# A change to a kernel

A Trainium2 kernel in Tile. Each change is traced through the code before it is run; then its result is given, and at the end why.

## The inputs

From the reference program:

~~~python
kernel_name = 'mk_recurrent_d1_jaxref_r4_dee1c3'
_drawn_inputs = setup_inputs
def setup_inputs(seed: int=0):
    np.random.seed(seed)
    _w = jnp.asarray
    def _L0_attn_setup():
        import jax, jax.numpy as jnp
        import numpy as np
        B, S, H = (4, 512, 512)
        key = jax.random.key(seed)
        k1, k2, k3 = jax.random.split(key, 3)
        xav_qkv = float(np.sqrt(6.0 / (H + 3 * H)))
        xav_out = float(np.sqrt(6.0 / (H + H)))
        return {'hidden_states': jax.random.normal(k1, (B, S, H), dtype=jnp.float32), 'w_qkv': jax.random.uniform(k2, (3 * H, H), minval=-xav_qkv, maxval=xav_qkv, dtype=jnp.float32), 'b_qkv': jnp.zeros((3 * H,), dtype=jnp.float32), 'w_out': jax.random.uniform(k3, (H, H), minval=-xav_out, maxval=xav_out, dtype=jnp.float32), 'b_out': jnp.zeros((H,), dtype=jnp.float32)}
    _L0_attn_in = _L0_attn_setup()
    def _L0_ffn_setup():
        import jax, jax.numpy as jnp
        import numpy as np
        TOP_K = 2
        EPS = 1e-06
        key = jax.random.key(seed)
        ks = jax.random.split(key, 5)
        B, S, D, E = (4, 512, 512, 8)
        sd = 1.0 / np.sqrt(D)
        return {'x': jax.random.normal(ks[0], (B, S, D), jnp.float32), 'router_w': jax.random.normal(ks[1], (D, E), jnp.float32) * sd, 'router_b': jnp.zeros((E,), jnp.float32), 'expert_w': jax.random.normal(ks[2], (E, D, D), jnp.float32) * sd, 'expert_b': jnp.zeros((E, D), jnp.float32), 'proj_w': jax.random.normal(ks[3], (D, D), jnp.float32) * sd, 'proj_b': jnp.zeros((D,), jnp.float32), 'norm_w': jnp.ones((D,), jnp.float32)}
    _L0_ffn_in = _L0_ffn_setup()
    _d = {'L0_attn_hidden_states': _L0_attn_in['hidden_states'], 'L0_attn_w_qkv': _L0_attn_in['w_qkv'], 'L0_attn_b_qkv': _L0_attn_in['b_qkv'], 'L0_attn_w_out': _L0_attn_in['w_out'], 'L0_attn_b_out': _L0_attn_in['b_out'], 'L0_ffn_router_w': _L0_ffn_in['router_w'], 'L0_ffn_router_b': _L0_ffn_in['router_b'], 'L0_ffn_expert_w': _L0_ffn_in['expert_w'], 'L0_ffn_expert_b': _L0_ffn_in['expert_b'], 'L0_ffn_proj_w': _L0_ffn_in['proj_w'], 'L0_ffn_proj_b': _L0_ffn_in['proj_b'], 'L0_ffn_norm_w': _L0_ffn_in['norm_w']}
    _x0 = _d['L0_attn_hidden_states']
    _d['L0_attn_hidden_states'] = jax.random.normal(jax.random.fold_in(jax.random.key(seed), 1), (2, 1024, 512), dtype=_x0.dtype)
    del _x0
    return _d
def setup_inputs(seed=0):
    import zlib
    import numpy as np
    out = dict(_drawn_inputs(seed))
    spreads = {'L0_attn_b_qkv': (0.0, 0.1),
     'L0_attn_b_out': (0.0, 0.1),
     'L0_ffn_router_b': (0.0, 0.446),
     'L0_ffn_expert_b': (0.0, 0.8),
     'L0_ffn_proj_b': (0.0, 0.387),
     'L0_ffn_norm_w': (1.0, 0.2)}
    factors = {}
    for name, (base, spread) in spreads.items():
        noise = np.random.default_rng([zlib.crc32(name.encode()), seed]).standard_normal(out[name].shape)
        drawn = base * np.exp(spread * noise) if base else spread * noise
        out[name] = jnp.asarray(drawn.astype(out[name].dtype))
    for name, factor in factors.items():
        out[name] = (out[name] * factor).astype(out[name].dtype)
    return out
~~~

## The kernel

This version passes the check below.

~~~python
import math
from contextlib import ExitStack
import concourse.bass as bass
import concourse.tile as tile
from concourse import mybir
from concourse.bass import ds, ts
from concourse.masks import make_identity
from concourse._compat import with_exitstack
FP = mybir.dt.float32
BF = mybir.dt.bfloat16
I32 = mybir.dt.int32
AF = mybir.ActivationFunctionType
ALU = mybir.AluOpType
AX = mybir.AxisListType
ENG = mybir.EngineType
PSUM = bass.MemoryType.PSUM
DRAM = bass.MemoryType.DRAM
P = 128
LN_EPS = 1e-5
RMS_EPS = 1e-6
LOWEST = -3.0e38
@with_exitstack
def kernel_body(
    ctx: ExitStack,
    tc: tile.TileContext,
    hidden: bass.AP,
    w_qkvT: bass.AP,
    b_qkv: bass.AP,
    w_outT: bass.AP,
    b_out: bass.AP,
    router_w: bass.AP,
    router_b: bass.AP,
    expert_w: bass.AP,
    expert_b: bass.AP,
    proj_w: bass.AP,
    proj_b: bass.AP,
    norm_w: bass.AP,
    out: bass.AP,
):
    nc = tc.nc
    B, S, H = hidden.shape
    E = router_w.shape[1]
    KC = H // P
    NTOK = B * S
    NT = NTOK // P
    ST = S // P
    G = 4
    SH = S // 512
    NS = 2 * NT + E - 1
    NSP = NS + 1
    scale = 1.0 / math.sqrt(H)
    x_d = hidden.rearrange("b (t p) h -> p (b t) h", p=P)
    out_d = out.rearrange("b (t p) h -> p (b t) h", p=P)
    const = ctx.enter_context(tc.tile_pool(name="const", bufs=1))
    keep = ctx.enter_context(tc.tile_pool(name="keep", bufs=1))
    dram = ctx.enter_context(tc.tile_pool(name="dram", bufs=1, space=DRAM))
    ps_big = ctx.enter_context(tc.tile_pool(name="ps_big", bufs=2, space=PSUM))
    ps_mm = ctx.enter_context(tc.tile_pool(name="ps_mm", bufs=4, space=PSUM))
    def pool(name, bufs=1, side="left"):
        guard = tc.tile_pool(name=name, bufs=bufs, side=side, reuse_waits="tile")
        return guard, guard.__enter__()
    def close(guard):
        guard.__exit__(None, None, None)
    free = set()
    def traced():
        return nc.cur_bb.bb.instructions
    def keep_order():
        last = {}
        for ins in traced():
            if ins.name in free:
                continue
            if ins.engine in last:
                tc.add_manual_dep(
                    ins,
                    last[ins.engine],
                    mybir.DependencyInfo(
                        mybir.DependencyClass.NoSync, mybir.DependencyReason.DATA
                    ),
                    reason="written order",
                )
            last[ins.engine] = ins.name
    pe, dve, act, gps, sp = nc.tensor, nc.vector, nc.scalar, nc.gpsimd, nc.sync
    QP = P // 4
    def put(d, rows):
        sp.dma_start(d.rearrange("q p f -> p q f"), rows.rearrange("p (q f) -> p q f", q=4))
    def take(z, d):
        sp.dma_start(z.rearrange("p i f -> p (i f)"), d.rearrange("q (a i) f -> (q a) (i f)", i=4))
    def turn(dst, z, order="(a i)"):
        dve.transpose(
            dst.rearrange(f"p j {order} -> p i j a", a=QP),
            z.rearrange("p i (j b) -> p i j b", b=QP),
        )
    def spread(eng, z, rows):
        for q in range(4):
            eng.dma_start(
                z[ts(q, QP)], rows[:, ts(q, P)].rearrange("(i a) f -> a i f", a=QP)
            )
    def turn_w(dst, z):
        for r in range(KC):
            dve.transpose(
                dst[:, :, ts(r, P)].rearrange("p j (i a) -> p i j a", a=QP),
                z[:, ts(r, 4), :].rearrange("p i (j b) -> p i j b", b=QP),
            )
    def in_turn(a):
        return a.rearrange("p (q j b) -> p j q b", q=4, b=QP)
    def own(a):
        return a.rearrange("p (j q b) -> p j q b", q=4, b=QP)
    xnT = [keep.tile([P, KC, S], FP, tag=f"xnT{b}", name=f"xnT{b}") for b in range(B)]
    vo = [keep.tile([P, ST, H], FP, tag=f"vo{b}", name=f"vo{b}") for b in range(B)]
    wqk = keep.tile([P, KC, H], FP, name="wqk")
    PW = 2 * P
    NPB = ST // 2
    qT = keep.tile([P, NPB, KC, PW], FP, name="qT")
    wqkT = qT.rearrange("p k c f -> p (k c f)").rearrange("p (n f) -> p n f", f=H)
    xn_d = dram.tile([NTOK, H], FP, name="xn_d")
    ho_d = dram.tile([NS * P, H], FP, name="ho_d")
    raw_guard, raw = pool("raw", side="right")
    ln_guard, ln = pool("ln")
    E1 = E + 1
    HH = H // 2
    rwvo = ln.tile([P, KC, H + E1], FP, name="rwvo")
    rw = rwvo[:, :, HH : HH + E1]
    halves = ((0, HH), (HH + E1, HH))
    x = {}
    def load_x(t):
        x[t] = ln.tile([P, H], FP, tag="x", name=f"x{t}", bufs=8)
        sp.dma_start(x[t], x_d[:, t, :])
    wv_in = raw.tile([P, KC, H], FP, name="wv_in")
    wZ = [raw.tile([P, H // QP, P], FP, tag=f"wZ{i}", name=f"wZ{i}") for i in range(2)]
    wo = raw.tile([P, KC, H], FP, name="wo")
    bqkv = const.tile([P, 3, KC], FP, name="bqkv")
    bqk = const.tile([P, 2, KC], FP, name="bqk")
    def load_wv(c):
        sp.dma_start(wv_in[:, c, :], w_qkvT[ts(c, P), ts(2, H)])
    def load_wo(n):
        sp.dma_start(
            wo[:, :, ts(n, HH)], w_outT[:, ts(n, HH)].rearrange("(c p) h -> p c h", p=P)
        )
    act.dma_start(bqkv, b_qkv.rearrange("p (i c) -> p i c", i=3))
    act.dma_start(rw[:, :, 0:E], router_w.rearrange("(c p) e -> p c e", p=P))
    load_wv(0)
    load_wo(0)
    for c in range(1, KC):
        load_wv(c)
    for t in range(2):
        load_x(t)
    load_wo(1)
    spread(sp, wZ[0], w_qkvT[:, ts(0, H)])
    for t in range(2, 8):
        load_x(t)
    ident = const.tile([P, P], FP, name="ident")
    make_identity(nc, ident)
    for q in range(4):
        for j in range(KC):
            gps.tensor_copy(bqk[ts(q, QP), :, j], bqkv[ts(j, QP), 0:2, q])
    ln_eps = const.tile([P, 1], FP, name="ln_eps")
    gps.memset(ln_eps, LN_EPS)
    rms_eps = const.tile([P, 1], FP, name="rms_eps")
    gps.memset(rms_eps, RMS_EPS)
    order = const.tile([P, E], FP, name="order")
    for e in range(E):
        gps.memset(order[:, e : e + 1], float(E - e))
    ones = const.tile([P, P], FP, name="ones")
    gps.memset(ones, 1.0)
    rb = const.tile([P, E1], FP, name="rb")
    gps.dma_start(rb[:, 0:E], router_b.partition_broadcast(P))
    bo = const.tile([P, H], FP, name="bo")
    mv = const.tile([P, NT, 2], FP, name="mv")
    std = const.tile([P, NT], FP, name="std")
    rstd = const.tile([P, NT], FP, name="rstd")
    shift = const.tile([P, NT], FP, name="shift")
    lg1 = const.tile([P, NT, E1], FP, name="lg1")
    lg = lg1[:, :, 0:E]
    ssq = const.tile([P, NT], FP, name="ssq")
    rms = const.tile([P, NT], FP, name="rms")
    rrms = const.tile([P, NT], FP, name="rrms")
    u = const.tile([P, KC], FP, name="u")
    csc = const.tile([P, NT], FP, name="csc")
    wp = const.tile([P, 2, 2, NT], FP, name="wp")
    wgt, pos = wp[:, 0], wp[:, 1]
    tok = const.tile([P, NSP], I32, name="tok")
    wgt_m = const.tile([P, 2, NT], FP, name="wgt_m")
    posi_m = const.tile([P, 2, NT], I32, name="posi_m")
    esl = const.tile([P, NSP], I32, name="esl")
    upper = const.tile([P, P], FP, name="upper")
    gps.memset(upper, 1.0)
    gps.affine_select(
        out=upper, in_=upper, pattern=[[1, P]], base=0, channel_multiplier=-1,
        compare_op=ALU.is_gt, fill=0.0,
    )
    iota = const.tile([P, P], FP, name="iota")
    gps.iota(
        iota, [[1, P]], base=0, channel_multiplier=0, allow_small_or_imprecise_dtypes=True
    )
    mixed = const.tile([P, QP, 4], FP, name="mixed")
    gps.iota(
        mixed, [[1, QP], [QP, 4]], base=0, channel_multiplier=0,
        allow_small_or_imprecise_dtypes=True,
    )
    number = const.tile([P, 1], FP, name="number")
    gps.iota(
        number, [[0, 1]], base=0, channel_multiplier=1, allow_small_or_imprecise_dtypes=True
    )
    mix = const.tile([P, P], FP, name="mix")
    gps.tensor_scalar(mix, mixed.rearrange("p a i -> p (a i)"), number, None, ALU.is_equal)
    tpart = const.tile([P, 2, NT, 2], FP, name="tpart")
    gps.iota(
        tpart[:, :, :, 0], [[0, 2], [1, NT]], base=0, channel_multiplier=0,
        allow_small_or_imprecise_dtypes=True,
    )
    gps.iota(
        tpart[:, :, :, 1], [[0, 2], [0, NT]], base=0, channel_multiplier=1,
        allow_small_or_imprecise_dtypes=True,
    )
    carry = const.tile([P, E, NT], FP, name="carry")
    gps.memset(carry, 1.0)
    gps.memset(carry[:, :, 0:1], 0.0)
    def weighted(w_, bias, name):
        s_ = raw.tile([P, H], FP, tag="s", name=name, bufs=3)
        for c in range(KC):
            b_ = bias[:, c : c + 1]
            if c:
                dve.scalar_tensor_tensor(s_, w_[:, c, :], b_, s_, ALU.mult, ALU.add)
            else:
                dve.tensor_scalar(s_, w_[:, c, :], b_, None, ALU.mult)
        return s_
    def columns(s_, name):
        ps = ps_mm.tile([P, 512], FP, tag="mm", name=name)
        for c in range(KC):
            pe.matmul(
                ps[:, c : c + 1], lhsT=s_[:, ts(c, P)], rhs=ones[:, 0:1], start=True, stop=True
            )
        return ps[:, 0:KC]
    DIRECT = 4
    def norm(g):
        gs = ts(g, 2)
        two = (2 * g, 2 * g + 1)
        for t in two:
            st = ln.tile([P, 6], FP, tag="bnst", name=f"bnst{t}", bufs=4)
            dve.bn_stats(st, x[t])
            dve.bn_aggr(mv[:, t, :], st)
        act.activation(
            std[:, gs], mv[:, gs, 1:2].rearrange("p t o -> p (t o)"), AF.Sqrt, bias=ln_eps
        )
        dve.reciprocal(rstd[:, gs], std[:, gs])
        dve.scalar_tensor_tensor(
            shift[:, gs], mv[:, gs, 0:1].rearrange("p t o -> p (t o)"), -1.0, rstd[:, gs],
            ALU.mult, ALU.mult,
        )
        for t in two:
            scaled = dict(bias=shift[:, t : t + 1], scale=rstd[:, t : t + 1])
            if t < DIRECT:
                xw[t] = raw.tile([P, H], FP, tag="xw", name=f"xw{t}", bufs=DIRECT)
                act.activation(xw[t], x[t], AF.Identity, **scaled)
            xn_[t] = ln.tile([P, H], FP, tag="xn", name=f"xn{t}", bufs=5)
            act.activation(in_turn(xn_[t]), own(x[t]), AF.Identity, **scaled)
        if two[0] >= DIRECT:
            for t in two:
                xs[t] = dram.tile([4, P, P], FP, tag="xn_s", name=f"xn_s{t}", bufs=6)
                put(xs[t], xn_[t])
        for t in two:
            if t + 8 < NT:
                load_x(t + 8)
        for t in two:
            sp.dma_start(xn_d[ts(t, P), :], xn_[t])
        if two[0] >= DIRECT:
            for t in two:
                xz[t] = ln.tile([P, 4, P], FP, tag="xz", name=f"xz{t}", bufs=6)
                take(xz[t], xs.pop(t))
    xs, xz, xn_, xw = {}, {}, {}, {}
    def turn_x(t):
        dst = xnT[t // ST][:, :, ts(t % ST, P)]
        if t >= DIRECT:
            turn(dst, xz.pop(t))
            return
        ps = ps_mm.tile([P, 512], FP, tag="mm", name=f"xt{t}").rearrange(
            "p (j f) -> p j f", j=KC
        )
        for j in range(KC):
            pe.transpose(ps[:, j, :], xw[t][:, ts(j, P)], ident)
        dve.tensor_copy(dst, ps)
    wvT = {}
    def turn_wv(c):
        ps = ps_mm.tile([P, 512], FP, tag="mm", name=f"wvt{c}").rearrange(
            "p (o f) -> p o f", o=KC
        )
        for oc in range(KC):
            pe.transpose(ps[:, oc, :], wv_in[:, c, ts(oc, P)], ident)
        wvT[c] = raw.tile([P, KC, P], FP, name=f"wvT{c}")
        dve.tensor_copy(wvT[c], ps)
    def product_vo(n, hc):
        at_, size = halves[n]
        ps = ps_mm.tile([P, 512], FP, tag="mm", name=f"pvo{hc}_{n}")
        for c in range(KC):
            pe.matmul(
                ps[:, :size],
                lhsT=wvT[hc][:, c, :],
                rhs=wo[:, c, ts(n, HH)],
                start=(c == 0),
                stop=(c == KC - 1),
            )
        act.copy(rwvo[:, hc, at_ : at_ + size], ps[:, :size])
    turn_wv(0)
    turn_wv(1)
    for hc in range(KC):
        product_vo(0, hc)
        if hc + 2 < KC:
            turn_wv(hc + 2)
        if hc == 2:
            norm(0)
    turn_w(wqkT[:, 0:KC], wZ[0])
    product_vo(1, 0)
    norm(1)
    bb = raw.tile([P, KC], FP, name="bb")
    dve.tensor_tensor(bb, bqkv[:, 0, :], bqkv[:, 1, :], ALU.mult)
    product_vo(1, 1)
    sq_ = weighted(wqkT[:, 0:KC], bqk[:, 1], "sq")
    product_vo(1, 2)
    norm(2)
    product_vo(1, 3)
    pbb = ps_mm.tile([P, 512], FP, tag="mm", name="pbb")
    pe.matmul(pbb[:, 0:KC], lhsT=ones, rhs=bb, start=True, stop=True)
    dve.tensor_reduce(rb[:, E:E1], pbb[:, 0:KC], AX.X, ALU.add)
    turn_x(0)
    turn_x(1)
    dve.tensor_copy(rw[:, :, E], columns(sq_, "pw"))
    for t in range(NT):
        if t % 2 == 0 and t + 6 < NT:
            norm(t // 2 + 3)
        if t + 2 < NT:
            turn_x(t + 2)
        pv = ps_big.tile([P, 2, 512], FP, tag="big", name=f"pv{t}")
        for n, cols in enumerate((ds(0, HH + E1), ds(HH + E1, HH))):
            for c in range(KC):
                pe.matmul(
                    pv[:, n, : HH + E1 * (1 - n)],
                    lhsT=xnT[t // ST][:, c, ts(t % ST, P)],
                    rhs=rwvo[:, c, cols],
                    start=(c == 0),
                    stop=(c == KC - 1),
                )
        dst = vo[t // ST][:, t % ST, :].rearrange("p (n f) -> p n f", n=2)
        act.copy(dst, pv[:, :, 0:HH])
        dve.tensor_tensor(lg1[:, t, :], pv[:, 0, HH : HH + E1], rb, ALU.add)
        if t == 1:
            spread(sp, wZ[1], w_qkvT[:, ts(1, H)])
        if t == 2:
            gps.dma_start(bo, b_out.partition_broadcast(P))
        if t == 4:
            turn_w(wqkT[:, KC:], wZ[1])
        if t == 6:
            sk_ = weighted(wqkT[:, KC:], bqk[:, 0], "sk")
        if t == 8:
            vb = weighted(wo, bqkv[:, 2], "vb")
        if t == 9:
            dve.tensor_copy(u, columns(sk_, "pu"))
        if t == 11:
            pvb = ps_mm.tile([P, 512], FP, tag="mm", name="pvb")
            pe.matmul(pvb, lhsT=ones, rhs=vb, start=True, stop=True)
            dve.tensor_tensor(bo, pvb, bo, ALU.add)
            close(raw_guard)
            ew_guard, ewp = pool("ew", side="right")
            ew = ewp.tile([P, E, KC, H], FP, name="ew")
        if t == 12:
            for e in range(E):
                sp.dma_start(ew[:, e], expert_w[e].rearrange("(c p) f -> p c f", p=P))
    close(ln_guard)
    eb_guard, ebp = pool("eb", side="right")
    eb = ebp.tile([P, E, H], FP, name="eb")
    sp.dma_start(eb, expert_b.partition_broadcast(P))
    def queries(oc):
        ps = ps_big.tile([P, SH, 512], FP, tag="big", name=f"pq{oc}")
        for half in range(SH):
            for c in range(KC):
                pe.matmul(
                    ps[:, half, :],
                    lhsT=wqk[:, c, ts(oc, P)],
                    rhs=xnT[0][:, c, ts(half, 512)],
                    start=(c == 0),
                    stop=(c == KC - 1),
                )
        act.activation(
            qT[:, :, oc, :],
            ps.rearrange("p a (k f) -> p (a k) f", f=PW),
            AF.Identity,
            bias=u[:, oc : oc + 1],
        )
    def queries_of(k):
        for oc in range(KC):
            ps = ps_mm.tile([P, 512], FP, tag="mm", name=f"pr{k}_{oc}")
            for c in range(KC):
                pe.matmul(
                    ps[:, :PW],
                    lhsT=wqk[:, c, ts(oc, P)],
                    rhs=xnT[1][:, c, ts(k, PW)],
                    start=(c == 0),
                    stop=(c == KC - 1),
                )
            act.activation(qT[:, k, oc, :], ps[:, :PW], AF.Identity, bias=u[:, oc : oc + 1])
    def product(hc):
        ps = ps_mm.tile([P, 512], FP, tag="mm", name=f"pqk{hc}")
        for c in range(KC):
            pe.matmul(
                ps,
                lhsT=wqkT[:, c, ts(hc, P)],
                rhs=wqkT[:, KC + c, :],
                start=(c == 0),
                stop=(c == KC - 1),
            )
        act.copy(wqk[:, hc, :], ps)
    rt_guard, rt = pool("rt")
    def bc(a):
        return a.unsqueeze(2).to_broadcast([P, NT, E])
    hot = rt.tile([P, 2, NT, E], FP, name="hot")
    def first_max(src, n):
        m = rt.tile([P, NT], FP, name=f"m{n}")
        dve.tensor_reduce(m, src, AX.X, ALU.max)
        key = rt.tile([P, NT, E], FP, name=f"key{n}")
        dve.tensor_tensor(key, src, bc(m), ALU.is_equal)
        dve.tensor_tensor(
            key, key, order.unsqueeze(1).to_broadcast([P, NT, E]), ALU.mult
        )
        km = rt.tile([P, NT], FP, name=f"km{n}")
        dve.tensor_reduce(km, key, AX.X, ALU.max)
        dve.tensor_tensor(hot[:, n], key, bc(km), ALU.is_equal)
        return m
    m1 = first_max(lg, 0)
    rest = rt.tile([P, NT, E], FP, name="rest")
    dve.scalar_tensor_tensor(rest, hot[:, 0], LOWEST, lg, ALU.mult, ALU.add)
    m2 = first_max(rest, 1)
    ex = rt.tile([P, NT], FP, name="ex")
    dve.tensor_tensor(ex, m2, m1, ALU.subtract)
    act.activation(ex, ex, AF.Exp)
    both = rt.tile([P, E, NT], FP, name="both")
    dve.tensor_tensor(both.rearrange("p e t -> p t e"), hot[:, 0], hot[:, 1], ALU.add)
    upto = rt.tile([P, E, NT], FP, name="upto")
    def flat(a):
        return a.rearrange("p a b -> p (a b)")
    dve.tensor_tensor_scan(flat(upto), flat(carry), flat(both), 0.0, ALU.mult, ALU.add)
    before = rt.tile([P, E, NT], FP, name="before")
    dve.tensor_tensor(before, upto, both, ALU.subtract)
    product(0)
    product(1)
    pk = ps_mm.tile([P, 512], FP, tag="mm", name="pk")
    pe.matmul(pk[:, 0:E], lhsT=ones, rhs=upto[:, :, NT - 1], start=True, stop=True)
    pr_ = ps_mm.tile([P, 512], FP, tag="mm", name="prank")
    pe.matmul(pr_[:, : E * NT], lhsT=upper, rhs=flat(both), start=True, stop=False)
    pe.matmul(pr_[:, : E * NT], lhsT=ones, rhs=flat(before), start=False, stop=True)
    cnt = rt.tile([P, E], I32, name="cnt")
    dve.tensor_scalar(cnt, pk[:, 0:E], float(P - 1), None, ALU.add)
    dve.tensor_scalar(cnt, cnt, 7, None, ALU.logical_shift_right)
    nsl = rt.tile([P, E], FP, name="nsl")
    dve.tensor_copy(nsl, cnt)
    end = rt.tile([P, E], FP, name="end")
    dve.tensor_tensor_scan(end, ones[:, 0:E], nsl, 0.0, ALU.mult, ALU.add)
    first = rt.tile([P, E], FP, name="first")
    dve.tensor_tensor(first, end, nsl, ALU.subtract)
    dve.tensor_scalar(first, first, float(P), None, ALU.mult)
    row = rt.tile([P, E, NT], FP, name="row")
    dve.tensor_tensor(
        row,
        pr_[:, : E * NT].rearrange("p (e t) -> p e t", e=E),
        first.unsqueeze(2).to_broadcast([P, E, NT]),
        ALU.add,
    )
    for n in range(2):
        dve.tensor_tensor(
            hot[:, n], hot[:, n], row.rearrange("p e t -> p t e"), ALU.mult
        )
    dve.tensor_reduce(pos, hot, AX.X, ALU.add)
    loi = rt.tile([P, 2, NT], I32, name="loi")
    dve.tensor_copy(loi, pos)
    dve.tensor_scalar(loi, loi, P - 1, None, ALU.bitwise_and)
    lo = rt.tile([P, 2, NT], FP, name="lo")
    dve.tensor_copy(lo, loi)
    hi = rt.tile([P, 2, NT], FP, name="hi")
    dve.tensor_tensor(hi, pos, lo, ALU.subtract)
    dve.tensor_scalar(hi, hi, 1.0 / P, None, ALU.mult)
    tsel = rt.tile([P, 2 * NT, 2, NSP], BF, name="tsel")
    hsel = rt.tile([P, 2 * NT, NSP], BF, name="hsel")
    dve.tensor_tensor(
        hsel,
        iota[:, 0:NSP].unsqueeze(1).to_broadcast([P, 2 * NT, NSP]),
        flat(hi).unsqueeze(2).to_broadcast([P, 2 * NT, NSP]),
        ALU.is_equal,
    )
    tp = tpart.rearrange("p n t k -> p (n t) k")
    for k in range(2):
        dve.tensor_tensor(
            tsel[:, :, k, :],
            hsel,
            tp[:, :, k].unsqueeze(2).to_broadcast([P, 2 * NT, NSP]),
            ALU.mult,
        )
    product(2)
    product(3)
    queries(0)
    pt_ = ps_mm.tile([P, 512], FP, tag="mm", name="ptok")
    LG = 8
    for g in range(2 * NT // LG):
        lsel = rt.tile([P, LG, P], BF, tag="lsel", name=f"lsel{g}", bufs=4)
        dve.tensor_tensor(
            lsel,
            mixed.rearrange("p a i -> p (a i)").unsqueeze(1).to_broadcast([P, LG, P]),
            flat(lo)[:, ts(g, LG)].unsqueeze(2).to_broadcast([P, LG, P]),
            ALU.is_equal,
        )
        for j in range(LG):
            i = g * LG + j
            pe.matmul(
                pt_[:, : 2 * NSP],
                lhsT=lsel[:, j, :],
                rhs=tsel[:, i].rearrange("p k s -> p (k s)"),
                start=(i == 0),
                stop=(i == 2 * NT - 1),
            )
    tk = rt.tile([P, 2, NSP], FP, name="tk")
    dve.tensor_copy(tk.rearrange("p k s -> p (k s)"), pt_[:, : 2 * NSP])
    dve.scalar_tensor_tensor(
        tok, tk[:, 0, :], float(P), tk[:, 1, :], ALU.mult, ALU.add
    )
    past = rt.tile([P, NSP, E], FP, name="past")
    dve.tensor_tensor(
        past,
        iota[:, 0:NSP].unsqueeze(2).to_broadcast([P, NSP, E]),
        end.unsqueeze(1).to_broadcast([P, NSP, E]),
        ALU.is_ge,
    )
    npast = rt.tile([P, NSP], FP, name="npast")
    dve.tensor_reduce(npast, past, AX.X, ALU.add)
    dve.tensor_scalar(esl, npast, float(E - 1), None, ALU.min)
    den2 = rt.tile([P, NT], FP, name="den2")
    dve.tensor_scalar(den2, ex, 1.0, None, ALU.add)
    dve.reciprocal(wgt[:, 0], den2)
    dve.tensor_tensor(wgt[:, 1], ex, wgt[:, 0], ALU.mult)
    dve.tensor_scalar(csc, lg1[:, :, E], scale, None, ALU.mult)
    close(rt_guard)
    queries(1)
    pm = ps_mm.tile([P, 512], FP, tag="mm", name="pm")
    pe.matmul(
        pm[:, : 4 * NT], lhsT=mix, rhs=wp.rearrange("p k n t -> p (k n t)"), start=True, stop=True
    )
    pm_ = pm[:, : 4 * NT].rearrange("p (k n t) -> p k n t", k=2, n=2)
    dve.tensor_copy(wgt_m, pm_[:, 0])
    dve.tensor_copy(posi_m, pm_[:, 1])
    for oc in range(2, KC):
        queries(oc)
    pw_guard, pwp = pool("pw")
    pw = pwp.tile([P, KC, H], FP, name="pw")
    mo_guard, mo = pool("mo", bufs=3)
    LR = 8
    regs, xg, xs, sz, gT = {}, {}, {}, {}, {}
    def expert_of(s):
        if s % LR == 0:
            n = min(LR, NS - s)
            was = len(traced())
            _, got = nc.values_load_multi_w_load_instructions(
                esl[0:1, s : s + n],
                engines=(ENG.PE, ENG.DVE),
                min_val=0,
                max_val=E - 1,
                skip_runtime_bounds_check_because="a count of comparisons, held below E",
            )
            regs.update({s + i: r for i, r in enumerate(got)})
            free.update(ins.name for ins in traced()[was:])
        return regs.pop(s)
    def gather(s):
        xg[s] = mo.tile([P, H], FP, tag="xg", name=f"xg{s}")
        gps.indirect_dma_start(
            out=xg[s],
            out_offset=None,
            in_=xn_d,
            in_offset=bass.IndirectOffsetOnAxis(ap=tok[:, s : s + 1], axis=0),
        )
    def put_s(s):
        xs[s] = dram.tile([4, P, P], FP, tag="xs", name=f"xs{s}", bufs=4)
        put(xs[s], xg.pop(s))
    def take_s(s):
        sz[s] = mo.tile([P, 4, P], FP, tag="sz", name=f"sz{s}")
        take(sz[s], xs.pop(s))
    def turn_s(s):
        gT[s] = mo.tile([P, KC, P], FP, tag="gT", name=f"gT{s}", bufs=2)
        turn(gT[s], sz.pop(s), "(i a)")
    def expert(s):
        r = expert_of(s)
        ph = ps_mm.tile([P, 512], FP, tag="mm", name=f"ph{s}")
        g_ = gT.pop(s)
        for c in range(KC):
            pe.matmul(
                ph,
                lhsT=g_[:, c, :],
                rhs=ew[:, ds(r, 1), c, :].rearrange("p e f -> p (e f)"),
                start=(c == 0),
                stop=(c == KC - 1),
            )
        h = mo.tile([P, H], FP, tag="h", name=f"h{s}")
        dve.tensor_tensor(
            h, ph, eb[:, ds(r, 1), :].rearrange("p e f -> p (e f)"), ALU.add
        )
        act.activation(h, h, AF.Silu)
        act.dma_start(ho_d[ts(s, P), :], h)
    steps = ((gather, 4), (put_s, 3), (take_s, 2), (turn_s, 1), (expert, 0))
    def pipeline(steps, i, n):
        for step, lead in steps:
            if 0 <= i + lead < n:
                step(i + lead)
    for s in range(-steps[0][1], NS):
        pipeline(steps, s, NS)
        if s == LR:
            for q in range(4):
                sp.dma_start(
                    pw[ts(q, QP)], proj_w[ts(q, P), :].rearrange("(j b) f -> b j f", b=QP)
                )
    close(mo_guard)
    close(eb_guard)
    close(ew_guard)
    KH = KC // 2
    NP = NT // 2
    at_guard, at = pool("at", bufs=2)
    cm_guard, cm = pool("cm", bufs=2)
    pb = cm.tile([P, H], FP, name="pb", bufs=1)
    nw = cm.tile([P, H], FP, name="nw", bufs=1)
    hg, cs, cz, ct, xr, y = {}, {}, {}, {}, {}, {}
    ps_, pz, pT, den, rden, base = {}, {}, {}, {}, {}, {}
    sw, tw = {}, {}
    def left(k):
        a_ = qT[:, k % NPB]
        return [a_[:, ds(h * KH, KH), ts(i, P)] for i in range(2) for h in range(2)]
    def right(b):
        return [xnT[b][:, ds(h * KH, KH), ts(n, 512)] for h in range(2) for n in range(2)]
    def sum_left(k):
        a11, a12, a21, a22 = left(k)
        w_ = at.tile([P, 3, KH, P], FP, tag="sw", name=f"sw{k}")
        s2, s3, s4 = (w_[:, i] for i in range(3))
        gps.tensor_tensor(s3, a11, a21, ALU.subtract)
        gps.tensor_tensor(a21, a21, a22, ALU.add)
        gps.tensor_tensor(s2, a21, a11, ALU.subtract)
        gps.tensor_tensor(s4, a12, s2, ALU.subtract)
        sw[k] = a21, s2, s3, s4
    def sum_right(b):
        b11, b12, b21, b22 = right(b)
        w_ = at.tile([P, 3, KH, 512], FP, tag="tw", name=f"tw{b}", bufs=1)
        t2, t3, t4 = (w_[:, i] for i in range(3))
        dve.tensor_tensor(t3, b22, b12, ALU.subtract)
        dve.tensor_tensor(b12, b12, b11, ALU.subtract)
        dve.tensor_tensor(t2, b22, b12, ALU.subtract)
        dve.tensor_tensor(t4, b21, t2, ALU.subtract)
        tw[b] = b12, t2, t3, t4
    def fetch(t):
        hg[t] = []
        for n in range(2):
            g_ = cm.tile([P, H], FP, tag=f"hg{n}", name=f"hg{n}_{t}")
            gps.indirect_dma_start(
                out=g_,
                out_offset=None,
                in_=ho_d,
                in_offset=bass.IndirectOffsetOnAxis(ap=posi_m[:, n, t : t + 1], axis=0),
            )
            hg[t].append(g_)
    def combine(t):
        a_, b_ = hg.pop(t)
        act.activation(a_, a_, AF.Copy, scale=wgt_m[:, 0, t : t + 1])
        cb = cm.tile([P, H], FP, tag="cb", name=f"cb{t}")
        dve.scalar_tensor_tensor(cb, b_, wgt_m[:, 1, t : t + 1], a_, ALU.mult, ALU.add)
        cs[t] = dram.tile([4, P, P], FP, tag="cs", name=f"cs{t}", bufs=4)
        put(cs[t], cb)
    def take_c(t):
        cz[t] = cm.tile([P, 4, P], FP, tag="cz", name=f"cz{t}")
        take(cz[t], cs.pop(t))
        xr[t] = cm.tile([P, H], FP, tag="xr", name=f"xr{t}")
        sp.dma_start(xr[t], xn_d[ts(t, P), :])
    def turn_c(t):
        ct[t] = cm.tile([P, KC, P], FP, tag="ct", name=f"ct{t}")
        turn(ct[t], cz.pop(t), "(i a)")
        gps.tensor_tensor(in_turn(xr[t]), in_turn(xr[t]), own(pb), ALU.add)
    def project(t):
        po = ps_mm.tile([P, 512], FP, tag="mm", name=f"po{t}")
        c_ = ct.pop(t)
        for c in range(KC):
            pe.matmul(
                po, lhsT=c_[:, c, :], rhs=pw[:, c, :], start=(c == 0), stop=(c == KC - 1)
            )
        y[t] = cm.tile([P, H], FP, tag="y", name=f"y{t}", bufs=4)
        dve.tensor_tensor(own(y[t]), own(po), in_turn(xr.pop(t)), ALU.add)
        act.activation(po, y[t], AF.Square, accum_out=ssq[:, t : t + 1])
    def gates(ts_):
        g_ = ds(ts_[0], len(ts_))
        act.activation(rms[:, g_], ssq[:, g_], AF.Sqrt, bias=rms_eps, scale=1.0 / H)
        dve.reciprocal(rrms[:, g_], rms[:, g_])
        for t in ts_:
            base[t] = cm.tile([P, H], FP, tag="base", name=f"base{t}", bufs=4)
            sp.dma_start(base[t], x_d[:, t, :])
            dve.scalar_tensor_tensor(y[t], y[t], rrms[:, t : t + 1], nw, ALU.mult, ALU.mult)
            act.activation(y[t], y[t], AF.Silu)
            bg = cm.tile([P, H], FP, tag="bg", name=f"bg{t}", bufs=1)
            gps.tensor_tensor(bg, bo, y[t], ALU.mult)
            gps.tensor_tensor(base[t], base[t], bg, ALU.add)
    def softmax(t, sc):
        nm = at.tile([P, 1], FP, tag="nm", name=f"nm{t}")
        dve.tensor_reduce(nm, sc, AX.X, ALU.max)
        ct_ = csc[:, t : t + 1]
        dve.tensor_scalar(nm, nm, -scale, ct_, ALU.mult, ALU.subtract)
        dve.tensor_tensor(nm, nm, ct_, ALU.add)
        pr = at.tile([P, S], FP, tag="pr", name=f"pr{t}")
        den[t] = at.tile([P, 1], FP, tag="den", name=f"den{t}", bufs=4)
        act.activation(in_turn(pr), own(sc), AF.Exp, bias=nm, scale=scale, accum_out=den[t])
        ps_[t] = dram.tile([4, P, 2 * P], FP, tag="ps", name=f"ps{t}", bufs=4)
        put(ps_[t], pr)
    def inverse(t):
        rden[t] = at.tile([P, 1], FP, tag="rden", name=f"rden{t}", bufs=4)
        dve.reciprocal(rden[t], den.pop(t))
    def scores(t):
        sc = ps_big.tile([P, SH, 512], FP, tag="big", name=f"sc{t}")
        for half in range(SH):
            for c in range(KC):
                pe.matmul(
                    sc[:, half, :],
                    lhsT=qT[:, t // 2 % NPB, c, ts(t % 2, P)],
                    rhs=xnT[t // ST][:, c, ts(half, 512)],
                    start=(c == 0),
                    stop=(c == KC - 1),
                )
        softmax(t, sc.rearrange("p a f -> p (a f)"))
        inverse(t)
    def pair_scores(k):
        a11, a12, a21, a22 = left(k)
        b11, b12, b21, b22 = right(k // NPB)
        (s1, s2, s3, s4), (t1, t2, t3, t4) = sw.pop(k), tw[k // NPB]
        sc = at.tile([P, 2, 2, 512], FP, tag="sc", name=f"sc{k}", bufs=1)
        c11, c12, c21, c22 = (sc[:, i, n] for i in range(2) for n in range(2))
        banks = []
        def times(l_, r_):
            if not banks:
                big = ps_big.tile([P, 2, 512], FP, tag="big", name=f"pp{k}")
                banks.extend((big[:, 0], big[:, 1]))
            ps = banks.pop(0)
            for c in range(KH):
                pe.matmul(
                    ps, lhsT=l_[:, c, :], rhs=r_[:, c, :], start=(c == 0), stop=(c == KH - 1)
                )
            return ps
        def plus(dst, ps, other):
            dve.tensor_tensor(dst, ps, other, ALU.add)
        act.copy(c11, times(a11, b11))
        yield
        plus(c12, times(s2, t2), c11)
        yield
        plus(c21, times(s3, t3), c12)
        yield
        p5 = times(s1, t1)
        plus(c22, p5, c21)
        plus(c12, p5, c12)
        yield
        plus(c21, times(a22, t4), c21)
        yield
        p3 = times(s4, b22)
        softmax(2 * k + 1, sc[:, 1].rearrange("p n f -> p (n f)"))
        plus(c12, p3, c12)
        yield
        plus(c11, times(a12, b21), c11)
        softmax(2 * k, sc[:, 0].rearrange("p n f -> p (n f)"))
        yield
    def take_p(t):
        pz[t] = at.tile([P, 4, 2 * P], FP, tag="pz", name=f"pz{t}")
        take(pz[t], ps_.pop(t))
    def turn_p(t):
        pT[t] = at.tile([P, ST, P], FP, tag="pT", name=f"pT{t}")
        turn(pT[t], pz.pop(t))
    def attend(t, widths):
        b, qt = divmod(t, ST)
        p_, g_, x_, r_ = pT.pop(t), y.pop(t), base.pop(t), rden.pop(t)
        o = at.tile([P, H], FP, tag="o", name=f"o{t}")
        at_ = 0
        for w_ in widths:
            cols = ds(at_, w_)
            po = ps_mm.tile([P, 512], FP, tag="mm", name=f"so{t}_{at_}")
            for kt in range(ST):
                pe.matmul(
                    po[:, :w_],
                    lhsT=p_[:, kt, :],
                    rhs=vo[b][:, kt, cols],
                    start=(kt == 0),
                    stop=(kt == ST - 1),
                )
            o_ = o[:, cols]
            dve.scalar_tensor_tensor(o_, po[:, :w_], r_, g_[:, cols], ALU.mult, ALU.mult)
            dve.tensor_tensor(o_, o_, x_[:, cols], ALU.add)
            sp.dma_start(out_d[:, t, cols], o_)
            at_ += w_
    def both_of(step, k):
        if k < NP:
            for t in (2 * k, 2 * k + 1):
                step(t)
    both_of(fetch, 0)
    sum_left(1)
    scores(0)
    both_of(combine, 0)
    both_of(fetch, 1)
    take_p(0)
    scores(1)
    both_of(take_c, 0)
    sp.dma_start(pb, proj_b.partition_broadcast(P))
    take_p(1)
    sum_right(0)
    queries_of(0)
    for k in range(NP):
        more = k + 1 < NP
        if more:
            n = pair_scores(k + 1)
            if k:
                both_of(turn_c, k + 1)
            next(n)
            next(n)
            next(n)
            turn_p(2 * k)
            next(n)
            if k == 0:
                both_of(turn_c, 0)
                both_of(combine, 1)
            next(n)
            turn_p(2 * k + 1)
            next(n)
            next(n)
            if k == 0:
                both_of(take_c, 1)
                queries_of(1)
                both_of(project, 0)
                sp.dma_start(nw, norm_w.partition_broadcast(P))
                both_of(inverse, 1)
                gates((0, 1))
                both_of(turn_c, 1)
                both_of(fetch, 2)
                both_of(project, 1)
                gates((2, 3))
                both_of(combine, 2)
            else:
                if k + 1 < NPB:
                    queries_of(k + 1)
                both_of(combine, k + 2)
                both_of(project, k + 1)
                both_of(inverse, k + 1)
                gates((2 * k + 2, 2 * k + 3))
            both_of(take_c, k + 2)
            both_of(take_p, k + 1)
            if k + 2 == NPB:
                sum_right(1)
            if k + 2 < NP:
                sum_left(k + 2)
        else:
            both_of(turn_p, k)
        attend(2 * k, (H,))
        attend(2 * k + 1, (H,) if more else (HH, P, P))
        both_of(fetch, k + 3)
    for guard in (cm_guard, at_guard, pw_guard):
        close(guard)
    keep_order()
_INS = [
    "L0_attn_hidden_states",
    "L0_attn_w_qkv",
    "L0_attn_b_qkv",
    "L0_attn_w_out",
    "L0_attn_b_out",
    "L0_ffn_router_w",
    "L0_ffn_router_b",
    "L0_ffn_expert_w",
    "L0_ffn_expert_b",
    "L0_ffn_proj_w",
    "L0_ffn_proj_b",
    "L0_ffn_norm_w",
]
def kernel(**inputs):
    import numpy as _np
    import concourse.bacc as _bacc
    import concourse.tile as _tile
    from concourse import mybir as _mybir
    from concourse.bass_utils import run_bass_kernel_spmd as _run
    laid = {n: _np.asarray(inputs[n]) for n in _INS}
    laid["L0_attn_w_qkv"] = laid["L0_attn_w_qkv"].T
    laid["L0_attn_w_out"] = laid["L0_attn_w_out"].T
    laid["L0_attn_b_qkv"] = laid["L0_attn_b_qkv"].reshape(-1, 128).T
    nc = _bacc.Bacc("TRN2", target_bir_lowering=False, num_devices=1)
    arrays, args = {}, []
    for name in _INS:
        a = _np.ascontiguousarray(laid[name])
        arrays[f"in_{name}_dram"] = a
        args.append(
            nc.dram_tensor(
                f"in_{name}_dram", a.shape, _mybir.dt.from_np(a.dtype), kind="ExternalInput"
            ).ap()
        )
    shape = inputs["L0_attn_hidden_states"].shape
    args.append(
        nc.dram_tensor(
            "out_0_dram", shape, _mybir.dt.from_np(_np.dtype("float32")), kind="ExternalOutput"
        ).ap()
    )
    with _tile.TileContext(nc) as tc:
        kernel_body(tc, *args)
    r = _run(nc, [arrays], core_ids=[0])
    return r.results[0]["out_0_dram"]
~~~

## The check

Each version is built for the chip and then run in the instruction-level simulator with its race detector on. The run must end, and the outputs must be finite and agree with the reference within bounds. A version can fail by a data race, a semaphore race, a deadlock, NaN or inf, wrong values, a read of memory that it has not written, or a refusal by the build. The simulator fills memory that was never written with NaN and refuses most reads of bytes that still belong to an earlier tile. Tile gives a tile its slot at its first write; tiles of one tag take their slots in the order in which the code first writes them, while other ready work may be reordered; a deadlock over slots is found when the kernel is built.

## Change 1, to the kernel above

~~~diff
--- before.py
+++ after.py
@@ -54,11 +54,11 @@
     const = ctx.enter_context(tc.tile_pool(name="const", bufs=1))
     keep = ctx.enter_context(tc.tile_pool(name="keep", bufs=1))
     dram = ctx.enter_context(tc.tile_pool(name="dram", bufs=1, space=DRAM))
-    ps_big = ctx.enter_context(tc.tile_pool(name="ps_big", bufs=2, space=PSUM))
     ps_mm = ctx.enter_context(tc.tile_pool(name="ps_mm", bufs=4, space=PSUM))
-    def pool(name, bufs=1, side="left"):
-        guard = tc.tile_pool(name=name, bufs=bufs, side=side, reuse_waits="tile")
+    def pool(name, bufs=1, side="left", **where):
+        guard = tc.tile_pool(name=name, bufs=bufs, side=side, reuse_waits="tile", **where)
         return guard, guard.__enter__()
+    ps_guard, ps_big = pool("ps_big", bufs=2, space=PSUM)
     def close(guard):
         guard.__exit__(None, None, None)
     free = set()
@@ -385,9 +385,9 @@
             AF.Identity,
             bias=u[:, oc : oc + 1],
         )
-    def queries_of(k):
+    def queries_of(k, bank):
         for oc in range(KC):
-            ps = ps_mm.tile([P, 512], FP, tag="mm", name=f"pr{k}_{oc}")
+            ps = bank(f"pr{k}_{oc}")
             for c in range(KC):
                 pe.matmul(
                     ps[:, :PW],
@@ -667,11 +667,13 @@
     def take_c(t):
         cz[t] = cm.tile([P, 4, P], FP, tag="cz", name=f"cz{t}")
         take(cz[t], cs.pop(t))
+    def fetch_x(t):
         xr[t] = cm.tile([P, H], FP, tag="xr", name=f"xr{t}")
         sp.dma_start(xr[t], xn_d[ts(t, P), :])
     def turn_c(t):
         ct[t] = cm.tile([P, KC, P], FP, tag="ct", name=f"ct{t}")
         turn(ct[t], cz.pop(t), "(i a)")
+    def add_b(t):
         gps.tensor_tensor(in_turn(xr[t]), in_turn(xr[t]), own(pb), ALU.add)
     def project(t):
         po = ps_mm.tile([P, 512], FP, tag="mm", name=f"po{t}")
@@ -721,19 +723,14 @@
                     stop=(c == KC - 1),
                 )
         softmax(t, sc.rearrange("p a f -> p (a f)"))
-        inverse(t)
     def pair_scores(k):
         a11, a12, a21, a22 = left(k)
         b11, b12, b21, b22 = right(k // NPB)
         (s1, s2, s3, s4), (t1, t2, t3, t4) = sw.pop(k), tw[k // NPB]
         sc = at.tile([P, 2, 2, 512], FP, tag="sc", name=f"sc{k}", bufs=1)
         c11, c12, c21, c22 = (sc[:, i, n] for i in range(2) for n in range(2))
-        banks = []
         def times(l_, r_):
-            if not banks:
-                big = ps_big.tile([P, 2, 512], FP, tag="big", name=f"pp{k}")
-                banks.extend((big[:, 0], big[:, 1]))
-            ps = banks.pop(0)
+            ps = ps_s.tile([P, 512], FP, tag="s", name=f"pp{k}")
             for c in range(KH):
                 pe.matmul(
                     ps, lhsT=l_[:, c, :], rhs=r_[:, c, :], start=(c == 0), stop=(c == KH - 1)
@@ -798,60 +795,65 @@
     both_of(fetch, 1)
     take_p(0)
     scores(1)
+    close(ps_guard)
+    ps_guard, ps_s = pool("ps_s", bufs=4, space=PSUM)
     both_of(take_c, 0)
+    both_of(fetch_x, 0)
     sp.dma_start(pb, proj_b.partition_broadcast(P))
     take_p(1)
+    sp.dma_start(nw, norm_w.partition_broadcast(P))
     sum_right(0)
-    queries_of(0)
+    both_of(inverse, 0)
+    queries_of(0, lambda name: ps_mm.tile([P, 512], FP, tag="mm", name=name))
     for k in range(NP):
         more = k + 1 < NP
         if more:
             n = pair_scores(k + 1)
             if k:
                 both_of(turn_c, k + 1)
+                both_of(add_b, k + 1)
+                if k + 2 < NP:
+                    sum_left(k + 2)
             next(n)
             next(n)
+            if k == 0:
+                both_of(combine, 1)
+                both_of(take_c, 1)
             next(n)
             turn_p(2 * k)
             next(n)
             if k == 0:
                 both_of(turn_c, 0)
-                both_of(combine, 1)
+                both_of(add_b, 0)
             next(n)
             turn_p(2 * k + 1)
             next(n)
             next(n)
             if k == 0:
-                both_of(take_c, 1)
-                queries_of(1)
+                both_of(turn_c, 1)
+                sum_left(2)
+                both_of(fetch, 2)
+            if k + 1 < NPB:
+                queries_of(k + 1, lambda name: ps_s.tile([P, 512], FP, tag="s", name=name))
+            both_of(combine, k + 2)
+            if k == 0:
                 both_of(project, 0)
-                sp.dma_start(nw, norm_w.partition_broadcast(P))
-                both_of(inverse, 1)
-                gates((0, 1))
-                both_of(turn_c, 1)
-                both_of(fetch, 2)
-                both_of(project, 1)
-                gates((2, 3))
-                both_of(combine, 2)
-            else:
-                if k + 1 < NPB:
-                    queries_of(k + 1)
-                both_of(combine, k + 2)
-                both_of(project, k + 1)
-                both_of(inverse, k + 1)
-                gates((2 * k + 2, 2 * k + 3))
+                both_of(fetch_x, 1)
+                both_of(add_b, 1)
+            both_of(project, k + 1)
+            both_of(fetch, k + 3)
+            both_of(inverse, k + 1)
+            both_of(take_p, k + 1)
+            gates(range(0, 4) if k == 0 else (2 * k + 2, 2 * k + 3))
             both_of(take_c, k + 2)
-            both_of(take_p, k + 1)
+            both_of(fetch_x, k + 2)
             if k + 2 == NPB:
                 sum_right(1)
-            if k + 2 < NP:
-                sum_left(k + 2)
         else:
             both_of(turn_p, k)
         attend(2 * k, (H,))
         attend(2 * k + 1, (H,) if more else (HH, P, P))
-        both_of(fetch, k + 3)
-    for guard in (cm_guard, at_guard, pw_guard):
+    for guard in (cm_guard, at_guard, pw_guard, ps_guard):
         close(guard)
     keep_order()
 _INS = [
~~~

### Trace

1. The hunks, in order.
 - `ps_big` leaves `ctx` for the `pool` helper (`ps_guard`), opened after `ps_mm`; `pool` gains `**where`.
 - `queries_of(k, bank)` takes its PSUM tile from a callable.
 - `take_c` loses the `xr` load to `fetch_x`; `turn_c` loses the `gps` add to `add_b`.
 - `scores` loses `inverse(t)`; `times` takes a `[P, 512]` tile of tag `s` from `ps_s`.
 - Before the loop: `close(ps_guard)`, `ps_s` with 4 bufs, `fetch_x` 0, the `nw` load and `inverse` 0.
 - Loop: `combine`, `take_c`, `turn_c`, `sum_left`, `fetch`, `take_p` and `gates` move.

2. PSUM space. `ps_mm` has 4 tiles of 512 fp32 (2 KiB), so 4 banks. `ps_big` has 2 tiles of `[P, 2, 512]`, 4 banks. `ps_s` has 4 tiles of 2 KiB, 4 banks. At most 8 banks are live, which is all the Trainium skill's PSUM page gives per partition. `ps_big` was opened last among the PSUM pools, so closing it first is nested within PSUM. Pools `pw`, `at`, `cm` are still open then, but they are SBUF pools. How the builder treats `side` and `reuse_waits` on a PSUM pool is not printed; nothing visible opposes it.

3. Is any `ps_big` tile requested after the close? Its users are the `pv` loop, `queries` and `scores`. `scores(0)` and `scores(1)` are the only `scores` calls and both precede the close. `times` now reads `ps_s`, bound before the first `next(n)` because a generator body runs only then. The last big tile, sc1, is read by the DVE max and the ACT Exp of `softmax(1)`; the first `ps_s` tile in those banks must follow its release, and neither reader depends on `ps_s`.

4. Slots of tag `s`. `pair_scores(1)` makes seven tiles over 4 slots. Each is consumed by `act.copy` or `plus` near its matmuls; `p5` is read by two `plus` lines before the next `times`; `p3` is read after `softmax(2 * k + 1, ...)`, with only one further tile still to come. Seven yields meet 2+1+1+1+1+1 = 7 calls of `next`. `queries_of(1)` then takes four more tiles, each read by ACT. No PE wait points at a later instruction.

5. Who makes `rden` now? `both_of(inverse, 0)` makes 0 and 1 before the loop, and `both_of(inverse, k + 1)` makes the rest. Trip 0 makes 2 and 3, so 4 slots fill; `attend(0)` and `attend(1)` release two before trip 1 makes 4 and 5. `den` is written by each Exp before its `inverse`. Every `attend` finds its key.

6. Trip 0, `take_c(2)` before `turn_c(0)`. Tag `cz` has 2 slots, held by cz0 and cz1. The SP loads of cz2 and cz3 therefore block until DVE runs `turn_c(0)` and `turn_c(1)`. `keep_order` fixes each engine's order, so does DVE need a later SP item first? Between them DVE has c21's `plus`, `turn_p(0)` and the `p5` sums. `turn_p(0)` reads pz0, and cz0, cz1, xr0, xr1, pb, pz1 and nw were all queued on SP earlier. The puts of cs2 and cs3 come before the blocked takes. No cycle here.

7. Trip 0, `both_of(turn_c, 1)` before `both_of(project, 0)`. Tag `ct` has 2 slots, held by ct0 and ct1, so DVE stops at `turn_c(2)` until PE has read them in `project(0)` and `project(1)`. Can PE get there while DVE is stopped? PE's next work is `queries_of(1)`: its `s` slots were freed by `plus` instructions written before the stop, and its evacuations are on ACT. ACT's earlier work, the Exp of `softmax(2)`, uses `nm` from DVE before the stop. Then po0 and po1 use `ps_mm`, whose previous tiles are `queries_of(0)`'s, evacuated by ACT. All matmuls of t=0 and t=1 can finish without any DVE instruction after the stop, so ct0 and ct1 are released. cz2 arrives by step 6. The suspected deadlock does not form.

8. `xr`, 2 slots. xr0 and xr1 load before the loop; `add_b` 0 follows the `pb` load. `project(0)` pops them. `fetch_x(1)` fills xr2 and xr3 afterwards, `add_b(1)` adds, `project(1)` reads. `fetch_x(2)` comes after `project(1)`, and trip 1's opening `add_b(2)` reads it. Middle trip k=3: `add_b(4)` uses what `fetch_x(4)` brought in trip 2. Last, k=6: `add_b(7)` uses trip 5's load. Written before read throughout.

9. `hg`, `cb`, `cs`. `fetch(2)` follows `combine(1)`, which frees its slots; `fetch(3)` follows `combine(2)`. In trip k≥1, `fetch(k+3)` follows `combine(k+2)`. `cs` tiles are in DRAM, and cs0 is taken long before cs4 is written. GpSimd in trip 0 runs `add_b` 0, `sum_left(2)`, `fetch(2)`, `add_b` 1, `fetch(3)`, gates. `add_b` 1 waits for SP, which waits for DVE's `project(0)`; that stands on DVE behind `combine(2)`, which needs the data from `fetch(2)`, earlier on the GpSimd queue. The dependence runs forward only.

10. `sum_left` overwrites `a21` in `qT`. `sum_left(3)` now runs before `pair_scores(2)`: qT[3] against qT[2], distinct; sw3 takes sw1's slot, whose PE reads belong to trip 0. At k=2, `sum_left(4)` uses qT[0], filled by `queries_of(0)` and last read by `scores(1)` before that. At k=5, `sum_left(7)` uses qT[3], refilled by `queries_of(3)` in trip 2 after `pair_scores(3)`. `queries_of(3)` also precedes `sum_right(1)`, which changes `xnT[1]`. Values stay right.

11. `gates(range(0, 4))` gives `ds(0, 4)`; ssq columns 0 to 3 come from both projects before it, and nw is loaded. `y` and `base` hold four tiles each, exactly full; trip 1's y4, y5, base4, base5 take slots that `attend(0)` and `attend(1)` release. For later trips the tuple gives two columns. `pz`: `take_p(k+1)` follows both `turn_p` of the trip.

12. Operands: the same instructions on the same engines; the moved GpSimd ops touch no PSUM. Bank sharing shrinks, as each product has its own bank tile.

13. The riskiest new access is `turn_c(2)` into ct0's slot ahead of `project(0)`; PE reaches `pe.matmul(po, lhsT=c_[:, c, :], ...)` with nothing owed by DVE, which closes it. A lesser doubt is the mid-kernel PSUM pool swap under builder rules not printed. The forecast is a pass.

Verdict before the run: it passes the check (chance of passing: 88 in 100).

### Result

The version passed the check.

## Why change 1 passed

A near version deadlocked:

~~~text
DeadlockException: Deadlock detected!
Tile xr2_1929 (needed by I-1930, InstDMACopy from kernel.py::671) is waiting for a slot of tag 'xr' of pool 'cm' (bufs=2); all of that tag's slots are held by xr0_1865, xr1_1869.
If the tiles on a line above must be live at the same time, raise bufs= for their tag or give some of them another tag.
  line 891, in kernel: with _tile.TileContext(nc) as tc:
~~~

From that version to this one:

~~~diff
--- before.py
+++ after.py
@@ -668,4 +668,5 @@
         cz[t] = cm.tile([P, 4, P], FP, tag="cz", name=f"cz{t}")
         take(cz[t], cs.pop(t))
+    def fetch_x(t):
         xr[t] = cm.tile([P, H], FP, tag="xr", name=f"xr{t}")
         sp.dma_start(xr[t], xn_d[ts(t, P), :])
@@ -673,4 +674,5 @@
         ct[t] = cm.tile([P, KC, P], FP, tag="ct", name=f"ct{t}")
         turn(ct[t], cz.pop(t), "(i a)")
+    def add_b(t):
         gps.tensor_tensor(in_turn(xr[t]), in_turn(xr[t]), own(pb), ALU.add)
     def project(t):
@@ -797,4 +799,5 @@
     ps_guard, ps_s = pool("ps_s", bufs=4, space=PSUM)
     both_of(take_c, 0)
+    both_of(fetch_x, 0)
     sp.dma_start(pb, proj_b.partition_broadcast(P))
     take_p(1)
@@ -809,4 +812,5 @@
             if k:
                 both_of(turn_c, k + 1)
+                both_of(add_b, k + 1)
                 if k + 2 < NP:
                     sum_left(k + 2)
@@ -821,4 +825,5 @@
             if k == 0:
                 both_of(turn_c, 0)
+                both_of(add_b, 0)
             next(n)
             turn_p(2 * k + 1)
@@ -834,4 +839,6 @@
             if k == 0:
                 both_of(project, 0)
+                both_of(fetch_x, 1)
+                both_of(add_b, 1)
             both_of(project, k + 1)
             both_of(fetch, k + 3)
@@ -840,4 +847,5 @@
             gates(range(0, 4) if k == 0 else (2 * k + 2, 2 * k + 3))
             both_of(take_c, k + 2)
+            both_of(fetch_x, k + 2)
             if k + 2 == NPB:
                 sum_right(1)
~~~

Trip 0 calls `both_of(take_c, 1)` before `both_of(project, 0)`. Tag `xr` has 2 slots, held by xr0 and xr1 until `project` reads them in `in_turn(xr.pop(t))` on DVE. The split keeps the early part to `cz` alone: `both_of(fetch_x, 1)` and `both_of(add_b, 1)` stand after `both_of(project, 0)`, so xr2 and xr3 wait only on earlier work.

In the near version the `xr` load is part of `take_c`, and the message names xr2 waiting for slots held by xr0 and xr1. `keep_order` fixes each engine's order. On SP the take into cz3 follows the blocked xr2 load; on DVE `turn_c(3)` needs cz3 and stands before the `project(0)` add that would free xr0. That closes a cycle. A second, likely one runs through GpSimd: the `pb` add on xr2 stood before `both_of(fetch, 2)`, which feeds `both_of(combine, 2)`, also ahead of `project(0)` on DVE. The message gives only the slot wait, not the chain; the chain is read from the code.

The deciding rule, from the code and the message: with 2 slots and a fixed order on every engine, a load must not stand, on its own queue, ahead of work that its slot's release needs.

On a chip. No chip run of this version is shown, and a pass in the simulator leaves that open.

The trace in hindsight. The forecast was right. Steps 8 and 9 decided it: "`fetch_x(1)` fills xr2 and xr3 afterwards", and the GpSimd chain that "runs forward only". The near run shows this to be the place that breaks, while step 13 named `turn_c(2)` on `ct` as riskiest. Step 7's account of `ct` holds on recount.

Step 12, "Bank sharing shrinks": false. Before the change `banks.extend((big[:, 0], big[:, 1]))` already gave each product a whole 2 KiB bank; only the two-bank tile became single-bank tiles. Its "the same instructions" is also not exact: `gates(range(0, 4))` issues one Sqrt and one reciprocal over four columns where two calls issued two of each, as step 11 implies.

The pass settles the doubt of steps 2 and 13 about swapping PSUM pools mid-kernel, a point that rested on unprinted builder rules.

To carry over. When a load that shares a helper with another is moved earlier under a fixed per-engine order, count each tag's slots in it and check that the reader releasing the old tile does not stand, on its own engine, behind work that needs a later item of the blocked queue.
